# Spiking attention layer with log-distance bias and routed expert feed-forward

A Trainium2 kernel in raw Bass, and a series of changes to it. Each change is traced through the code, then its result is given.

The kernel handles 4096 rows of 256 values as 32 tiles of 128 rows, with one hand-written program per engine and semaphores for every dependence between engines. In the first phase the Scalar engine normalizes each tile into one of four `xn` buffers, TensorE transposes and projects it into PSUM banks, and the Vector engine compares the results with thresholds to make q, k and v spikes. GpSimd raises variances and square sums to the power -0.5, and SP stores each normalized tile, together with its rms factor, in `rows_a`. A second phase forms attention outputs in eight chunks of four tiles and projects them. A last phase gathers routed rows for up to 39 expert slots, runs the up and down products, and scatters the results to `out`.

## The inputs

The reference program's inputs, by name, type and shape:

~~~text
L0_attn_query: float32 [1, 4096, 256]
L0_attn_Wq: float32 [256, 256]
L0_attn_bq: float32 [256]
L0_attn_Wk: float32 [256, 256]
L0_attn_bk: float32 [256]
L0_attn_Wv: float32 [256, 256]
L0_attn_bv: float32 [256]
L0_attn_Wo: float32 [256, 256]
L0_attn_bo: float32 [256]
L0_attn_gq: float32 [256]
L0_attn_betaq: float32 [256]
L0_attn_gk: float32 [256]
L0_attn_betak: float32 [256]
L0_attn_gv: float32 [256]
L0_attn_betav: float32 [256]
L0_attn_go: float32 [256]
L0_attn_betao: float32 [256]
L0_attn_scale: float32 []
L0_ffn_scale: float32 [256]
L0_ffn_centroids: float32 [8, 256]
L0_ffn_up_w: float32 [8, 256, 1024]
L0_ffn_down_w: float32 [8, 512, 256]
~~~

## The kernel

This version passes the check below. Parts that the changes do not touch are left out, as marked.

~~~python
from contextlib import ExitStack
import concourse.bass as bass
from concourse import mybir
ALU = mybir.AluOpType
ACT = mybir.ActivationFunctionType
AX = mybir.AxisListType
F32 = mybir.dt.float32
F32R = mybir.dt.float32r
BF16 = mybir.dt.bfloat16
I32 = mybir.dt.int32
U16 = mybir.dt.uint16
P = 128
N = 4096
D = 256
DC = D // P
NT = N // P
E = 8
HID = 512
HC = HID // P
ST = NT + E - 1
RING = 6
CH = 4
CT = CH * P
NCH = NT // CH
YW = 3 * D + E
ROWA = 2 * D + 2
RA = 12
LN_EPS = 1e-5
RMS_EPS = 1e-6
G_, B_, BETA_, FS_, SCALE_ = 0, 8, 16, 24, 26
NV = 27
C_NEAR, C_TRI, C_PICK, C_SCAN, C_HEAD, C_SUM, C_END = 0, 384, 640, 896, 1024, 1152, 1280
WARM = 6
UP_AT = {7 * u // 4: u for u in range(2 * E)}
DOWN_FREED = {1: (4,), 3: (5,), 5: (0, 6), 7: (1, 2, 3, 7)}
def build(nc, x, wq, wk, wv, wo, vectors, centroids, up_w, down_w, consts, blocks, eye, out):
    with ExitStack() as ctx:
        sem = lambda name: ctx.enter_context(nc.semaphore(name))
        block_arena = [(nc.sbuf_base + 63) // 64 * 64]
        def place(name, shape, dt, at=None):
            size = 4 if dt in (F32, F32R, I32) else 2
            for n in shape[1:]:
                size *= n
            size = (size + 31) // 32 * 32
            if at is None:
                at = block_arena[0]
                block_arena[0] += size
            return nc.alloc_sbuf_tensor_at(name, shape, dt, offset=at), at
# ... lines 49 to 141 left out
        HT = NT // 2
# ... lines 143 to 151 left out
        def over_weights(name, n, shape, dt=F32):
            made = []
            for k in range(n):
                made.append(place(f"{name}{k}", shape, dt, at=over[0])[0])
                over[0] += 4 * shape[1] * (shape[2] if len(shape) > 2 else 1)
            return made
# ... lines 158 to 165 left out
        bank = [ctx.enter_context(nc.psum_tensor(f"bank{k}", [P, 512], F32)) for k in range(8)]
        rows_a = nc.dram_tensor("rows_a", (N, ROWA), F32, kind="Internal").ap()
        rows_s = nc.dram_tensor("rows_s", (N, D), BF16, kind="Internal").ap()
# ... lines 169 to 215 left out
        eht_done, eht_kept, down_done, z_done, g_done, sg_done, o_done = (
            sem("eht_done"), sem("eht_kept"), sem("down_done"), sem("z_done"), sem("g_done"), sem("sg_done"), sem("o_done"))
        def after(eng, s, count):
            if not isinstance(count, int) or count > 0:
                eng.wait_ge(s, count)
        def tile_of(buffer, t):
            return buffer[:, bass.ds(t, 1), :].rearrange("p a n -> p (a n)")
        def chain(eng, s):
            count = [0]
            def step(ins):
                count[0] += 1
                ins.then_inc(s, 1)
                eng.wait_ge(s, count[0])
            return step
        block = ctx.enter_context(nc.Block())
        @block.sync
        def _(sp):
            def load_x(t0, t1, done):
                sp.dma_start(xs[:, t0:t1, :], x[P * t0:P * t1, :].rearrange("(t p) n -> p t n", p=P)).then_inc(done, 16)
            def load_w(p, w):
                sp.dma_start(w_raw[:, p, :, 0:D], w.rearrange("(c p) n -> p c n", p=P)).then_inc(ld_w[p], 16)
# ... lines 237 to 246 left out
            for t in range(NT):
                sp.wait_ge(rms_put, t + 1)
                sp.dma_start(rows_a[t * P:(t + 1) * P, 0:D + 2], xn[t % 4][:, :]).then_inc(row_put[t % 4], 16)
                if t == NT // 2:
                    sp.dma_start(blk_tab[:, :].bitcast(U16), blocks).then_inc(ld_b, 16)
# ... lines 252 to 268 left out
        def _(pe):
# ... lines 270 to 293 left out
                    for oc in range(DC):
                        last = pe.matmul(into[:, ic * D:(ic + 1) * D],
                                         w_raw[:, p, oc, at + ic * P:at + (ic + 1) * P], w_ctr[:, p, oc, :],
                                         start=(oc == 0), stop=(oc == DC - 1))
                last.then_inc(w_turned, 1)
            def turn_centroids():
                pe.wait_ge(ld_c, 16)
                for c in range(DC):
                    pe.transpose(bank[3][:, 32 + E * c:32 + E * c + E], cen_raw[:, c * P:(c + 1) * P], ident[0:E, 0:E])
                pe.wait_ge(cen_scaled, 1)
                for c in range(DC):
                    last = pe.transpose(bank[3][:, E * c:E * c + E], cen_fs[:, 1 + c * P:1 + (c + 1) * P], ident[0:E, 0:E])
                last.then_inc(cen_turned, 1)
            def limits():
                pe.wait_ge(lim_made, 1)
                pe.wait_ge(vec_kept, 1)
                pe.wait_ge(fs_kept, 1)
                for n in range(8):
                    last = pe.matmul(bank[4 + n // 4][:, n % 4 * P:(n % 4 + 1) * P],
                                     ident[0:8, n:n + 1].broadcast_to([8, P]), lim8[:, 3, :], start=True, stop=True)
                last.then_inc(lim_rows, 1)
            def sums():
                pe.wait_ge(vec_kept, 1)
                pe.wait_ge(consts_set, 4)
                pe.matmul(bank[6][:, 8:16], mean_w[:, :], vc[:, B_:B_ + 8], start=True, stop=True)
                pe.wait_ge(sq_cen, 1)
                for c in range(DC):
                    last = pe.matmul(bank[6][:, 0:E], ones32[:, :], small[:, 64 + E * c:64 + E * c + E],
                                     start=(c == 0), stop=(c == DC - 1))
                last.then_inc(cen_summed, 1)
            def output_bias():
                pe.wait_ge(cols_made, 1)
                pe.wait_ge(ny_kept, 2)
                for n in range(DC):
                    for part in range(3):
                        at = 8 * part + 6 + n
                        last = pe.matmul(bank[6][32 * part:32 * part + 32, n * P:(n + 1) * P],
                                         b16[:, at:at + 1].broadcast_to([P, 32]), ident16[:, :], start=True, stop=True)
                last.then_inc(bo_rows, 1)
            def transpose_x(k, i):
                t, s = k + RA * i, k % 2
                pe.wait_ge(xn_done, t + 1)
                if k == 0:
                    pe.wait_ge(vec_kept, 1)
                    pe.wait_ge(cols_set, 2)
                after(pe, lo_done, t)
                for c in range(DC):
                    last = pe.transpose(xt_bank[:, c * P:(c + 1) * P], xn[k % 4][:, 1 + c * P:1 + (c + 1) * P], ident[:, :])
                last.then_inc(xt_done, 1)
            def project(k, i):
                t, s = k + RA * i, k % 2
                if k == 0:
                    pe.wait_ge(w_split, 2)
                pe.wait_ge(lo_done, t + 1)
                for to, c0, c1, done in ((qk_bank[k % 3], 0, 2 * D, qk_done), (v_bank[s], 2 * D, YW, v_done)):
                    if done is qk_done:
                        if k >= 3:
                            pe.wait_ge(spiked, 3 * (t - 2))
                    else:
                        if k == 0:
                            pe.wait_ge(w_split, 3)
                            pe.wait_ge(cen_split, 1)
                            pe.wait_ge(thr_kept, 1)
                        after(pe, dots_done, t - 1)
                    for n, (left, right) in enumerate(((x_hi, w_hi), (x_hi, w_lo), (x_lo, w_hi))):
                        for c in range(DC):
                            last = pe.matmul(to[:, 0:c1 - c0], left[s][:, c, :], right[:, c, c0:c1],
                                             start=(n == 0 and c == 0), stop=(n == 2 and c == DC - 1))
                    last.then_inc(done, 1)
            def accumulate(k, i):
                t = k + RA * i
                if k == 0:
                    pe.wait_ge(b_kept, 1)
                    pe.matmul(bank[6][:, :], zeros16[:, 0:P], zeros16[:, :], start=True, stop=True)
                    pe.wait_ge(w_split, 4)
                    pe.wait_ge(ld_t, 16)
                pe.wait_ge(spiked, 3 * (t + 1))
                after(pe, qt_kept, t)
                for c in range(DC):
                    last = pe.transpose(qt_bank[:, 64 * c:64 * c + 64].bitcast(BF16),
                                        q_sp[:, k % RING, c * P:(c + 1) * P], ident16[:, :])
                last.then_inc(qt_done, 1)
                for c in range(DC):
                    pe.matmul(bank[6][:, c * P:(c + 1) * P], k_sp[:, k % RING, c * P:(c + 1) * P],
                              tile_of(v_sp, t)[:, c * P:(c + 1) * P], start=False, stop=False,
                              skip_group_check=True)
                pe.matmul(bank[6][:, D:2 * D], pick[:, bass.ds(4 * t, P)], tile_of(v_sp, t),
                          start=False, stop=False, skip_group_check=True).then_inc(sums_done, 1)
            def step_a(k, i):
                if k < NT:
                    transpose_x(k, i)
                if 0 <= k - 1 < NT:
                    project(k - 1, i)
                if 0 <= k - 3 < NT:
                    accumulate(k - 3, i)
            centre(0, bank[1])
            turn_centroids()
            centre(1, bank[2])
            step_a(0, 0)
            limits()
            pe.wait_ge(cen_kept, 1)
            centre(2, bank[3])
            sums()
            step_a(1, 0)
            centre(3, bank[7])
            step_a(2, 0)
            output_bias()
            step_a(3, 0)
            with pe.Fori(0, (NT - 8) // RA) as i:
                for k in range(4, 4 + RA):
                    step_a(k, i)
            for k in range(NT - 4, NT + 3):
                step_a(k, 0)
            def attend_near(c, h):
                ps, hs = bank[h], slice(h * P, (h + 1) * P)
                after(pe, at_spiked, DC * (c - 1) + h + 1)
                inside = [(b, side, j) for b in range(CH) for d in (2, 4, 8, 16)
                          for side, j in ((0, CH * c + b - d), (1, CH * c + b + d)) if 0 <= j < NT]
                for n, (b, side, j) in enumerate(inside):
                    pe.matmul(ps[:, b * P:(b + 1) * P], v_sp[:, j, hs], tri[:, side, :],
                              start=(n == 0), stop=False)
                for j in range(max(0, CH * c - 1), min(NT, CH * c + CH + 1)):
                    a, b = max(CH * c, j - 1), min(CH * c + CH, j + 2)
                    pe.matmul(ps[:, (a - CH * c) * P:(b - CH * c) * P], v_sp[:, j, hs],
                              near[:, (a - j + 1) * P:(b - j + 1) * P], start=False, stop=False)
            def attend_sums(c, h):
                ps, hs = bank[h], slice(h * P, (h + 1) * P)
                pe.matmul(ps[:, :], sc16[:, hs], blk_tab[:, c * CT:(c + 1) * CT], start=False, stop=False)
                for part in (m_hi, m_lo):
                    last = pe.matmul(ps[:, :], part[:, hs], q_t[:, c, h, :], start=False,
                                     stop=(part is m_lo))
                last.then_inc(at_done, 1)
            def attend(c):
                for h in range(DC):
                    attend_near(c, h)
                    attend_sums(c, h)
            def project_out(c):
                s = c % 2
                pe.wait_ge(at_spiked, DC * (c + 1))
                for pair in range(2):
                    ps = bank[2 + 2 * s + pair]
                    after(pe, s_made, CH * (c - 2) + 2 * pair + 2)
                    for n in range(2):
                        tl = 2 * pair + n
                        o = ps[:, n * D:(n + 1) * D]
                        for m, w in enumerate((wo_hi, wo_lo)):
                            for h in range(DC):
                                pe.matmul(o, a_sp[s][:, h, tl * P:(tl + 1) * P], w[:, h, :],
                                          start=(m == 0 and h == 0), stop=False)
                        last = pe.matmul(o, b_pick[0:96, :], b_row[0:96, 3 * D:4 * D], start=False, stop=True)
                    last.then_inc(wo_done, 1)
            pe.wait_ge(m_done, 1)
            pe.wait_ge(qt_kept, NT)
            pe.matmul(bank[7][:, 0:D], sum_rows, sc16[:, :], start=True, stop=True).then_inc(sv_done, 1)
            for h in range(DC):
                attend_near(0, h)
            pe.wait_ge(m_done, 2)
            pe.wait_ge(neg_made, 1)
            for c in range(DC):
                cs = slice(c * P, (c + 1) * P)
                pe.matmul(bank[7][:, c:c + 1], m_hi[:, cs], ones16[:, 0:1], start=True, stop=False)
                pe.matmul(bank[7][:, c:c + 1], m_lo[:, cs], ones16[:, 0:1], start=False, stop=False)
                last = pe.matmul(bank[7][:, c:c + 1], sc16[:, cs], neg16[:, 0:1], start=False, stop=True)
            last.then_inc(cvec_done, 1)
            pe.wait_ge(ld_b, 16)
            for h in range(DC):
                attend_sums(0, h)
            pe.wait_ge(hot_done, 1)
            pe.matmul(bank[6][:, 0:NT * E], scan_tri, hot16[:, :, :], start=True, stop=True)
            pe.matmul(bank[6][:, NT * E:2 * NT * E], ones16[:, :], hot16[:, :, :], start=True, stop=True) \
                .then_inc(ranks_done, 1)
# ... lines 465 to 467 left out
            for q in range(2):
                pe.wait_ge(slot_hot, q + 1)
                for n in range(HT):
                    last = pe.matmul(bank[6][:, 0:2 * ST], low_hot[q][:, n, :],
                                     high_id[q][:, n, :, :].rearrange("p a s -> p (a s)"),
                                     start=(q == 0 and n == 0), stop=(q == 1 and n == HT - 1))
            last.then_inc(slots_summed, 1)
            for k in range(4, NCH):
                attend(k)
                project_out(k - 1)
            def turn_rows(k, i):
                s = k + 4 * i
                pe.wait_ge(got_a[k % 4], 16 * (k // 4 + i + 1))
                after(pe, ext_kept, s)
                for c in range(DC):
                    last = pe.transpose(bank[7][:, c * P:(c + 1) * P], row_a[k % 4][:, c * P:(c + 1) * P], ident[:, :])
                last.then_inc(ext_done, 1)
            def turn_hidden(k, i):
                s = k + 4 * i
                if k == 0:
                    pe.wait_ge(slots_made, 1)
                pe.wait_ge(act_done, s + 1)
                after(pe, eht_kept, s)
                for c in range(HC):
                    last = pe.transpose(bank[6][:, c * P:(c + 1) * P], e_h[k % 2][:, c * P:(c + 1) * P], ident[:, :])
                last.then_inc(eht_done, 1)
            def expert_up(k, i, e):
# ... lines 495 to 498 left out
                pe.wait_ge(ext_high, s + 1)
                after(pe, act_done, s)
                hi, lo = (w[:, bass.ds(e, 1), :, :].rearrange("p a c n -> p (a c) n") for w in (up_hi, up_lo))
                for half in (1, 0):
                    for n, (left, w) in enumerate(((e_xh, hi), (e_xh, lo), (e_xl, hi))):
                        if half == 1 and n == 2:
                            pe.wait_ge(ext_kept, s + 1)
                        for c in range(DC):
                            last = pe.matmul(bank[half][:, :], left[k % 2][:, c, :],
                                             w[:, c, half * HID:(half + 1) * HID],
                                             start=(n == 0 and c == 0), stop=(n == 2 and c == DC - 1))
                    last.then_inc(up_done, 1)
            def expert_down(k, i):
# ... lines 512 to 525 left out
            def step_c(k, i):
                if k < ST:
                    e = pe.value_load(expert[0:1, bass.ds(k + 4 * i, 1)], min_val=0, max_val=E - 1)
                    if k > 0:
                        turn_rows(k, i)
                if 0 <= k - 2 < ST:
                    expert_down(k - 2, i)
                if 0 <= k - 1 < ST:
                    turn_hidden(k - 1, i)
                if k < ST:
                    expert_up(k, i, e)
# ... lines 537 to 547 left out
        def _(act):
# ... lines 549 to 556 left out
            def normalize(k, i):
                t = k + RA * i
                act.wait_ge(rstd_done, k // 2 + RA // 2 * i + 1)
                if k < 2:
                    act.wait_ge(x_first, 16)
                else:
                    act.wait_ge(x_loaded, 16 * (k // 4 + RA // 4 * i + 1))
                if k >= 4:
                    act.wait_ge(xt_done, t - 3)
                    act.wait_ge(sq_done, t - 3)
                    act.wait_ge(row_put[k % 4], 16 * (k // 4 + RA // 4 * i))
                act.activation(xn[k % 4][:, 0:D], tile_of(xs, t), ACT.Identity, bias=nmr[:, bass.ds(t, 1)],
                               scale=inv_std[:, bass.ds(t, 1), 0:1].rearrange("p a b -> p (a b)")).then_inc(xn_done, 1)
            def base(p):
                act.wait_ge(ld_w[p], 16)
                for oc in range(DC):
                    act.activation(w_raw[:, p, oc, 1:D], w_raw[:, p, oc, 1:D], ACT.Identity,
                                   bias=w_raw[:, p, oc, 0:1], scale=-1.0).then_inc(w_based, 1)
            def weights_high(p, source):
                act.wait_ge(w_turned, p + 1)
                into = w_hi[:, :, p * D:(p + 1) * D] if p < 3 else wo_hi[:, :, :]
                act.activation(into, source[:, :].rearrange("p (c n) -> p c n", c=DC), ACT.Copy,
                               scale=1.0 if p < 3 else -1.0).then_inc(w_high, 1)
# ... lines 580 to 582 left out
            act.wait_ge(fs_rows, 1)
            act.activation(fs_row[:, :], bank[5][:, 0:D], ACT.Copy).then_inc(fs_kept, 1)
            normalize(0, 0)
            weights_high(0, bank[1])
# ... lines 587 to 589 left out
            def keep_limits():
                act.wait_ge(lim_rows, 1)
                for h in range(2):
                    last = act.activation(thr[:, 512 * h:512 * h + 512], bank[4 + h][:, :], ACT.Copy)
                last.then_inc(thr_kept, 1)
            def keep_output_bias():
                act.wait_ge(bo_rows, 1)
                act.activation(b_row[0:96, 3 * D:4 * D], bank[6][0:96, 0:D], ACT.Copy).then_inc(b_kept, 1)
            def step_a(k, i):
                t, s = k + RA * i, k % 2
                if k < NT:
                    act.wait_ge(xt_done, t + 1)
                    act.activation(x_hi[s][:, :, :], xt_bank[:, 0:D].rearrange("p (c n) -> p c n", c=DC),
                                   ACT.Copy).then_inc(hi_done, 1)
                if k + 1 < NT:
                    normalize(k + 1, i)
                if k >= 1:
                    u, su = t - 1, (k - 1) % 2
                    act.wait_ge(qk_done, u + 1)
                    if k == 1:
                        act.wait_ge(table_read, 1)
                    for n in range(3):
                        if n == 2:
                            act.wait_ge(v_done, u + 1)
                        after(act, squared, 3 * (u - 1) + n + 1)
                        src = qk_bank[(k - 1) % 3][:, n * D:(n + 1) * D] if n < 2 else v_bank[su][:, 0:D]
                        act.activation(junk[n][:, :], src, ACT.Square,
                                       accum_out=tile_of(ss, u)[:, n:n + 1]).then_inc(squared, 1)
                    act.wait_ge(sq_done, u + 1)
                    after(act, nx_done, u)
                    act.activation(junk[3][:, :], sq[su][:, :], ACT.Square,
                                   accum_out=tile_of(dots, u)[:, E:E + 1]).then_inc(nx_done, 1)
# ... lines 622 to 634 left out
            def squares_out(k, i):
                c, s = k + 2 * i, k % 2
                for pair in range(2):
                    act.wait_ge(wo_done, 2 * c + pair + 1)
                    for n in range(2):
                        m = 2 * pair + n
                        after(act, wo_sq, CH * (c - 1) + m + 1)
                        act.activation(junk[m][:, :], bank[2 + 2 * s + pair][:, n * D:(n + 1) * D], ACT.Square,
                                       accum_out=ss_out(c, m)).then_inc(wo_sq, 1)
            def ss_out(c, n):
                return ss[:, bass.ds(c * CH + n, 1), 3:4].rearrange("p a b -> p (a b)")
            def high_parts(e):
                for half in range(DC):
                    if e == E - 1:
                        act.wait_ge(at_done, DC * NCH // 2 * (half + 1))
                    act.activation(up_hi[:, e, half, :], up_raw[:, e, half, :], ACT.Copy,
                                   scale=vc[:, FS_ + half:FS_ + half + 1]).then_inc(up_high, 1)
# ... lines 652 to 662 left out
            def turned_high(k, i):
                s = k + 4 * i
                act.wait_ge(ext_done, s + 1)
                after(act, up_done, 2 * (s - 1))
                act.activation(e_xh[k % 2][:, :, :], bank[7][:, 0:D].rearrange("p (c n) -> p c n", c=DC),
                               ACT.Copy).then_inc(ext_high, 1)
# ... lines 669 to 704 left out
        def _(dve):
            V = nc.vector
# ... lines 707 to 729 left out
            dve.wait_ge(vec_turned, 1)
            V.tensor_copy(vc[:, :], bank[4][:, 0:NV]).then_inc(vec_kept, 1)
            dve.wait_ge(vec_kept, 1)
            gain = vc[:, G_:G_ + 8]
            V.tensor_scalar(w_raw[:, 0:3, :, D:D + 1].rearrange("p a c n -> p (a c) n"), vc[:, B_:B_ + 6].unsqueeze(2),
                            -1.0, None, ALU.mult)
            def stats(k, i, part):
                t, two = k + RA * i, bass.ds(k // 2 * 2 + RA * i, 2)
                m, v = (mv2[:, k % 4 // 2 * 2:k % 4 // 2 * 2 + 2, n] for n in range(2))
                eps, ms = (var_in[:, two, n:n + 1].rearrange("p a b -> p (a b)") for n in range(2))
                if part == 0:
                    if k < 2:
                        dve.wait_ge(x_first, 16)
                    else:
                        dve.wait_ge(x_loaded, 16 * (k // 4 + RA // 4 * i + 1))
                    V.bn_stats(st6[:, k % 4, :], tile_of(xs, t)).then_inc(st_n, 1)
                if part == 1:
                    dve.wait_ge(st_n, t + 1)
                    dve.sem_inc(dve_passed, 1)
                    V.bn_aggr(mv2[:, k % 4, :], st6[:, k % 4, :]).then_inc(aggr_done, 1)
                if part == 2 and k % 2:
                    dve.wait_ge(aggr_done, t + 1)
                    V.tensor_scalar(eps, v, LN_EPS, None, ALU.add).then_inc(var_n, 1)
                    V.tensor_scalar(neg_mean[:, two], m, -1.0, None, ALU.mult)
                if part == 3 and k % 2:
                    dve.wait_ge(var_n, k // 2 + RA // 2 * i + 1)
                    V.reciprocal(inv_var[:, two], eps).then_inc(inv_n, 1)
                if part == 4 and k % 2:
                    dve.wait_ge(inv_n, k // 2 + RA // 2 * i + 1)
                    step_ms(V.tensor_tensor(ms, v, inv_var[:, two], ALU.mult), k, i)
                    V.tensor_scalar(ms, ms, RMS_EPS, None, ALU.add).then_inc(stats_done, 1)
            def step_ms(made, k, i):
                made.then_inc(ms_n, 1)
                dve.wait_ge(ms_n, k // 2 + RA // 2 * i + 1)
            def low_part(k, i):
                t, s = k + RA * i, k % 2
                dve.wait_ge(hi_done, t + 1)
                V.tensor_tensor(x_lo[s][:, :, :], xt_bank[:, 0:D].rearrange("p (c n) -> p c n", c=DC),
                                x_hi[s][:, :, :].bitcast(F32), ALU.subtract).then_inc(lo_done, 1)
            def centred(p):
                dve.wait_ge(sgn_rows, p // 2 + 1)
                V.scalar_tensor_tensor(w_ctr[:, p, :, :],
                                       bank[6 + p // 2][:, p % 2 * D:(p % 2 + 1) * D].unsqueeze(1).broadcast_to([P, DC, D]),
                                       -1.0, ctr[:, :, :], ALU.add, ALU.mult).then_inc(ctr_made, 1)
            def weights_low(p, source):
                dve.wait_ge(w_high, p + 1 if p < 1 else p + 2)
                hi, lo = (w[:, :, p * D:(p + 1) * D] if p < 3 else o[:, :, :] for w, o in ((w_hi, wo_hi), (w_lo, wo_lo)))
                V.scalar_tensor_tensor(lo, source[:, :].rearrange("p (c n) -> p c n", c=DC), 1.0 if p < 3 else -1.0,
                                       hi.bitcast(F32), ALU.mult, ALU.subtract).then_inc(w_split, 1)
# ... lines 779 to 800 left out
            step(V.tensor_copy(small[:, 88:96], bank[6][:, 8:16]))
            V.tensor_copy(ny[:, :], bank[6][:, 0:E]).then_inc(ny_kept, 2)
            def output_bias():
                bm, bc = small[:, 104:108], small[:, 112:120]
                step(V.tensor_scalar(sgn, gain, 0.0, 2.0, ALU.is_ge, ALU.mult))
                step(V.tensor_scalar(sgn, sgn, -1.0, None, ALU.add))
                step(V.tensor_tensor(bm, small[:, 88:96:2], small[:, 89:96:2], ALU.add))
                step(V.tensor_tensor(bc.rearrange("p (a b) -> p a b", b=2),
                                     vc[:, B_:B_ + 8].rearrange("p (a b) -> p a b", b=2),
                                     bm.unsqueeze(2).broadcast_to([P, 4, 2]), ALU.subtract))
                step(V.tensor_tensor(bc, bc, sgn, ALU.mult))
                for part in range(3):
                    last = V.tensor_copy(b16[:, 8 * part:8 * part + 8], bc)
                    if part < 2:
                        step(last)
                        step(V.tensor_tensor(bc, bc, b16[:, 8 * part:8 * part + 8], ALU.subtract))
                last.then_inc(cols_made, 1)
            def put_rms(k, i):
                t = k + RA * i
                dve.wait_ge(xn_done, t + 1)
                V.tensor_copy(xn[k % 4][:, D + 1:D + 2],
                              inv_std[:, bass.ds(t, 1), 1:2].rearrange("p a b -> p (a b)")).then_inc(rms_put, 1)
            def shifts(k, i):
                two = bass.ds(k + 2 + RA * i, 2)
                dve.wait_ge(group_n, k // 2 + 2 + RA // 2 * i)
                V.tensor_tensor(nmr[:, two], inv_std[:, two, 0:1].rearrange("p a b -> p (a b)"), neg_mean[:, two],
                                ALU.mult).then_inc(rstd_done, 1)
            def spikes(k, i, n):
                t, s = k + RA * i, k % 2
                if k == 0 and n == 2:
                    dve.wait_ge(thr_kept, 1)
                r = tile_of(rs, t)
                source = qk_bank[k % 3][:, n * D:(n + 1) * D] if n < 2 else v_bank[s][:, 0:D]
                into = (q_sp[:, k % RING, :], k_sp[:, k % RING, :], tile_of(v_sp, t))[n]
                V.scalar_tensor_tensor(into, source,
                                       r[:, n:n + 1], thr[:, n * D:(n + 1) * D], ALU.mult, ALU.is_ge).then_inc(spiked, 1)
            def keep_dots(k, i):
                V.tensor_copy(tile_of(dots, k + RA * i)[:, 0:E], v_bank[k % 2][:, D:D + E]).then_inc(dots_done, 1)
            def keep_qt(k, i):
                t = k + RA * i
                dve.wait_ge(qt_done, t + 1)
                at = k % CH * P
                V.tensor_copy(q_t[:, bass.ds(k // CH + RA // CH * i, 1), :, at:at + P].rearrange("p a c n -> p (a c) n"),
                              qt_bank[:, 0:P].bitcast(BF16).rearrange("p (c n) -> p c n", c=DC)).then_inc(qt_kept, 1)
            def step_a(k, i, ahead):
                if 0 < k < NT:
                    low_part(k, i)
                if k < NT:
                    put_rms(k, i)
                if ahead:
                    stats(k + 4, i, 0)
                if ahead:
                    stats(k + 4, i, 1)
                if 0 <= k - 2 < NT:
                    dve.wait_ge(rs_done, k - 1 + RA * i)
                for n in range(3):
                    if 0 <= k - 2 < NT:
                        spikes(k - 2, i, (2, 0, 1)[n])
                        if n == 0:
                            keep_dots(k - 2, i)
                    if ahead:
                        stats(k + 4, i, n + 2)
                if k % 2 == 0 and 4 <= k + 2 < NT:
                    shifts(k, i)
                if 0 <= k - 3 < NT:
                    keep_qt(k - 3, i)
            step_a(0, 0, True)
            step_a(1, 0, True)
            output_bias()
            weights_low(3, bank[7])
            step_a(2, 0, True)
            step(V.memset(b_pick[:, :], 0.0))
            for part in range(3):
                last = V.memset(b_pick[32 * part:32 * part + 1, :], 1.0)
            last.then_inc(consts_set, 1)
            step_a(3, 0, True)
            with dve.Fori(0, (NT - 8) // RA) as i:
                for k in range(4, 4 + RA):
                    step_a(k, i, True)
            for k in range(NT - 4, NT + 3):
                step_a(k, 0, False)
            dve.wait_ge(sums_done, NT)
            V.tensor_copy(sc16[:, :], bank[6][:, D:2 * D]).then_inc(m_done, 1)
# ... lines 884 to 894 left out
            A, B, HOT = ra[:, :, :], rb[:, :, :], hot[:, :, :]
            nx, rms = (m.rearrange("p t a -> p (t a)") for m in (dots[:, :, E:E + 1], inv_std[:, :, 1:2]))
            dve.wait_ge(dots_done, NT)
            dve.wait_ge(nx_done, NT)
# ... lines 899 to 911 left out
            def attention_spikes(k, i):
                c, s = k + 2 * i, k % 2
                after(dve, wo_done, 2 * (c - 1))
                for h in range(DC):
                    dve.wait_ge(at_done, DC * c + h + 1)
                    V.tensor_scalar(a_sp[s][:, h, :], bank[h][:, :], scale, thr2[:, h:h + 1], ALU.mult,
                                    ALU.is_ge).then_inc(at_spiked, 1)
# ... lines 919 to 963 left out
            def slot_ids():
                dve.wait_ge(slots_summed, 1)
                step(V.tensor_scalar(slot_f[:, :], bank[6][:, 0:ST], float(N), None, ALU.add))
                V.tensor_tensor(slot_id[:, :], slot_f[:, :], bank[6][:, ST:2 * ST], ALU.add).then_inc(slots_made, 1)
            def output_spikes(k, i):
                c, s = k + 2 * i, k % 2
                if c >= 2:
                    dve.wait_ge(s_put[s], 16 * (c // 2))
                for pair in range(2):
                    dve.wait_ge(wo_rs, 2 * c + pair + 1)
                    for n in range(2):
                        tl = 2 * pair + n
                        V.scalar_tensor_tensor(s_out[s][:, tl, :], bank[2 + 2 * s + pair][:, n * D:(n + 1) * D],
                                               tile_of(rs, c * CH + tl)[:, 3:4], thr[:, 3 * D:4 * D],
                                               ALU.mult, ALU.is_ge).then_inc(s_made, 1)
            def low_part_up(e):
                for half in range(DC):
                    dve.wait_ge(up_high, DC * e + half + 1)
                    last = V.scalar_tensor_tensor(up_lo[:, e, half, :], up_raw[:, e, half, :],
                                                  vc[:, FS_ + half:FS_ + half + 1],
                                                  up_hi[:, e, half, :].bitcast(F32), ALU.mult, ALU.subtract)
                last.then_inc(up_ready, 1)
# ... lines 986 to 994 left out
            def turned_low(k, i):
                s = k + 4 * i
                dve.wait_ge(ext_high, s + 1)
                after(dve, up_done, 2 * (s - 1))
                V.tensor_tensor(e_xl[k % 2][:, :, :], bank[7][:, 0:D].rearrange("p (c n) -> p c n", c=DC),
                                e_xh[k % 2][:, :, :].bitcast(F32), ALU.subtract).then_inc(ext_kept, 1)
# ... lines 1001 to 1003 left out
            def step_c(k, i):
# ... lines 1005 to 1009 left out
                if 0 <= k - 2 < ST:
                    dve.wait_ge(down_done, s - 1)
                    after(dve, sg_done, s - 3)
                    V.tensor_tensor(e_z[b][:, :], bank[2 + b][:, 0:D], row_a[(k - 2) % 4][:, 0:D], ALU.add).then_inc(z_done, 1)
                if 0 <= k - 1 < ST:
                    dve.wait_ge(d_high, s)
                    V.tensor_tensor(d_lo[:, :, :], down_sb[:, bass.ds(e, 1), :, :].rearrange("p a c n -> p (a c) n"),
                                    d_hi[:, :, :].bitcast(F32), ALU.subtract).then_inc(d_low, 1)
                    dve.wait_ge(hid_high, s)
# ... lines 1019 to 1042 left out
        def _(pool):
            G = nc.gpsimd
            step = chain(pool, pool_n)
            def held(s, count):
                after(pool, s, count)
                pool.sem_inc(pool_passed, 1)
            G.memset(eps3[:, :], D * LN_EPS)
            step(G.memset(half_neg[:, :, :], -0.5))
            for k in range(4):
                last = G.memset(xn[k][:, D:D + 1], 1.0)
            last.then_inc(cols_set, 1)
            G.memset(cen_fs[:, D:D + 1], 0.0).then_inc(cols_set, 1)
# ... lines 1055 to 1060 left out
                   allow_small_or_imprecise_dtypes=True).then_inc(tables_made, 1)
            G.iota(tile_base[:, :], [[P, NT]], base=-N, channel_multiplier=0,
                   allow_small_or_imprecise_dtypes=True).then_inc(tables_made, 1)
            G.iota(row_no[:, :], [[0, 1]], base=0, channel_multiplier=1,
                   allow_small_or_imprecise_dtypes=True).then_inc(tables_made, 1)
            G.iota(eidx[:, :], [[1, E]], base=E, channel_multiplier=0,
                   allow_small_or_imprecise_dtypes=True).then_inc(tables_made, 1)
            G.iota(lev[:, :], [[P, NT]], base=0, channel_multiplier=0,
                   allow_small_or_imprecise_dtypes=True).then_inc(tables_made, 1)
            G.iota(tile_no[:, :], [[1, ST]], base=0, channel_multiplier=0,
                   allow_small_or_imprecise_dtypes=True).then_inc(tables_made, 1)
            def inverse_stds(pair):
                held(stats_done, pair + 1)
                two = bass.ds(2 * pair, 2)
                G.tensor_tensor(inv_std[:, two, :], var_in[:, two, :], half_neg[:, :, :], ALU.pow).then_inc(group_n, 1)
                if isinstance(pair, int) and pair < 2:
                    held(group_n, pair + 1)
                    G.tensor_tensor(nmr[:, two], inv_std[:, two, 0:1].rearrange("p a b -> p (a b)"), neg_mean[:, two],
                                    ALU.mult).then_inc(rstd_done, 1)
            def norms(k, i):
                t, s = k + 4 * i, k % 2
                held(squared, 3 * (t + 1))
                held(rs_done, t - 1)
                G.tensor_tensor(pv[:, s, 0:3], tile_of(ss, t)[:, 0:3], eps3[:, :], ALU.add).then_inc(norm_n, 1)
                held(norm_n, t + 1)
                halves = half_neg[:, :, :].rearrange("p a b -> p (a b)")[:, 0:3]
                G.tensor_tensor(tile_of(rs, t)[:, 0:3], pv[:, s, 0:3], halves, ALU.pow).then_inc(rs_done, 1)
            def scaled(k, i):
                t = k + 4 * i
                held(xn_done, t + 1)
                held(nx_done, t - 1)
                G.tensor_tensor(sq[k % 2][:, :], xn[k % 4][:, 0:D], fs_row[:, :], ALU.mult).then_inc(sq_done, 1)
            def step_a(k, i, ahead):
                if k >= 1:
                    norms(k - 1, i)
                if k < NT:
                    scaled(k, i)
                if ahead and k % 2 == 1:
                    inverse_stds(k // 2 + 2 * i + 2)
            for pair in range(2):
                inverse_stds(pair)
            pool.wait_ge(ld_t, 16)
            G.tensor_scalar(neg16[:, :], sum_rows[:, 0:2], -16.0, None, ALU.mult).then_inc(neg_made, 1)
            pool.wait_ge(fs_kept, 1)
            for k in range(4):
                step_a(k, 0, True)
            with pool.Fori(0, NT // 4 - 3) as i:
                for k in range(4, 8):
                    step_a(k, i, True)
            for k in range(NT - 8, NT + 1):
                step_a(k, 0, k < NT - 4)
            def norms_out(k, i):
                c = k + 2 * i
                for pair in range(2):
                    of = lambda buffer: buffer[:, bass.ds(c * CH + 2 * pair, 2), 3:4].rearrange("p a b -> p (a b)")
                    held(wo_sq, CH * c + 2 * pair + 2)
                    held(wo_rs, 2 * c + pair - 1)
                    G.tensor_tensor(pv[:, pair, 0:2], of(ss), eps3[:, 0:2], ALU.add).then_inc(out_n, 1)
                    held(out_n, 2 * c + pair + 1)
                    G.tensor_tensor(of(rs), pv[:, pair, 0:2], half_neg[:, 0, :], ALU.pow).then_inc(wo_rs, 1)
            def gather_a(s):
                after(pool, o_done, s - 3)
                G.indirect_dma_start(row_a[s % 4][:, :], None, rows_a,
                                     bass.IndirectOffsetOnAxis(ap=slot_id[:, s:s + 1], axis=0),
                                     bounds_check=N - 1, oob_is_err=False).then_inc(got_a[s % 4], 16)
            def gather_s(s):
                G.indirect_dma_start(row_s[s % 4][:, :], None, rows_s,
                                     bass.IndirectOffsetOnAxis(ap=slot_id[:, s:s + 1], axis=0),
                                     bounds_check=N - 1, oob_is_err=False).then_inc(got_s[s % 4], 16)
            for c in range(NCH):
# ... lines 1131 to 1148 left out
            def scatter(s):
                pool.wait_ge(o_done, s + 1)
                G.indirect_dma_start(out, bass.IndirectOffsetOnAxis(ap=slot_id[:, s:s + 1], axis=0),
                                     e_o[s % 4][:, :], None, bounds_check=N - 1,
                                     oob_is_err=False).then_inc(sent[s % 4], 16)
# ... lines 1154 to 1161 left out
_NAMES = {"x": "L0_attn_query", "wq": "L0_attn_Wq", "wk": "L0_attn_Wk", "wv": "L0_attn_Wv", "wo": "L0_attn_Wo",
          "centroids": "L0_ffn_centroids", "up_w": "L0_ffn_up_w", "down_w": "L0_ffn_down_w"}
_VECTORS = ["L0_attn_gq", "L0_attn_gk", "L0_attn_gv", "L0_attn_go", "L0_attn_bq", "L0_attn_bk", "L0_attn_bv",
# ... lines 1165 to 1167 left out
    def bias(dist):
        n = dist + 1
        level = 12 - np.floor(np.log2(n)).astype(np.int64)
        return np.where(n >= N - 1, 0, level)
# ... lines 1172 to 1203 left out
def kernel(**inputs):
# ... lines 1205 to 1216 left out
    args = [nc.dram_tensor(f"in_{k}", arrays[k].shape, _mybir.dt.from_np(arrays[k].dtype), kind="ExternalInput").ap()
            for k in order]
    out = nc.dram_tensor("out_x", (N, D), F32, kind="ExternalOutput").ap()
# ... lines 1220 to 1223 left out
~~~

## The check

Each version is built for the chip and then run in the instruction-level simulator with its race detector on. The run must end, and the outputs must be finite and agree with the reference within bounds. A version can fail by a data race (a PSUM bank conflict among them), a semaphore race, a deadlock, NaN or inf, wrong values, a read of memory that it has not written, or a refusal by the build. The simulator fills memory that was never written with NaN and refuses most reads of bytes that still belong to an earlier tile.

## Change 1, to the kernel above

~~~diff
--- before.py
+++ after.py
@@ -845,8 +845,6 @@
             def step_a(k, i, ahead):
                 if 0 < k < NT:
                     low_part(k, i)
-                if k < NT:
-                    put_rms(k, i)
                 if ahead:
                     stats(k + 4, i, 0)
                 if ahead:
@@ -860,8 +858,6 @@
                             keep_dots(k - 2, i)
                     if ahead:
                         stats(k + 4, i, n + 2)
-                if k % 2 == 0 and 4 <= k + 2 < NT:
-                    shifts(k, i)
                 if 0 <= k - 3 < NT:
                     keep_qt(k - 3, i)
             step_a(0, 0, True)
@@ -1073,10 +1069,14 @@
                 held(stats_done, pair + 1)
                 two = bass.ds(2 * pair, 2)
                 G.tensor_tensor(inv_std[:, two, :], var_in[:, two, :], half_neg[:, :, :], ALU.pow).then_inc(group_n, 1)
-                if isinstance(pair, int) and pair < 2:
-                    held(group_n, pair + 1)
-                    G.tensor_tensor(nmr[:, two], inv_std[:, two, 0:1].rearrange("p a b -> p (a b)"), neg_mean[:, two],
-                                    ALU.mult).then_inc(rstd_done, 1)
+                held(group_n, pair + 1)
+                G.tensor_tensor(nmr[:, two], inv_std[:, two, 0:1].rearrange("p a b -> p (a b)"), neg_mean[:, two],
+                                ALU.mult).then_inc(rstd_done, 1)
+            def put_rms(k, i):
+                t = k + 4 * i
+                held(xn_done, t + 1)
+                G.tensor_copy(xn[k % 4][:, D + 1:D + 2],
+                              inv_std[:, bass.ds(t, 1), 1:2].rearrange("p a b -> p (a b)")).then_inc(rms_put, 1)
             def norms(k, i):
                 t, s = k + 4 * i, k % 2
                 held(squared, 3 * (t + 1))
@@ -1087,13 +1087,13 @@
                 G.tensor_tensor(tile_of(rs, t)[:, 0:3], pv[:, s, 0:3], halves, ALU.pow).then_inc(rs_done, 1)
             def scaled(k, i):
                 t = k + 4 * i
-                held(xn_done, t + 1)
                 held(nx_done, t - 1)
                 G.tensor_tensor(sq[k % 2][:, :], xn[k % 4][:, 0:D], fs_row[:, :], ALU.mult).then_inc(sq_done, 1)
             def step_a(k, i, ahead):
                 if k >= 1:
                     norms(k - 1, i)
                 if k < NT:
+                    put_rms(k, i)
                     scaled(k, i)
                 if ahead and k % 2 == 1:
                     inverse_stds(k // 2 + 2 * i + 2)
~~~

The change moves put_rms and the remaining nmr products from the Vector engine to GpSimd, and drops held(xn_done, t + 1) from scaled. Two things are to be checked: whether inverse_stds raises rstd_done for normalize without a circular wait through squared and xn_done, and whether every read of xn[k % 4] in scaled comes after the matching xn_done count.

Tiles 2p and 2p+1 form pair p, and `normalize(2p)` needs `rstd_done` at p+1. From p = 2 on, `inverse_stds` for pair p ends GpSimd's step 2p-3, behind `norms(2p-4)`, which needs `squared` at 3(2p-3), and `put_rms(2p-3)`, which needs `xn_done` at 2p-2. The Scalar engine squares tile 2p-4 in its step 2p-3 and normalizes tile 2p-3 in step 2p-4; `normalize(2p)` comes in step 2p-1. The Scalar engine's `sq_done` wait of 2p-2, in step 2p-2, is met by `scaled(2p-3)`, ahead of `inverse_stds`. `stats_done` at p+1 comes from Vector step 2p-3, whose `rs_done` wait of 2p-4, present from p = 3 on, is met in GpSimd step 2p-4. Each wait leads backwards, so no circle forms. `held(group_n, pair + 1)` puts the product after the pow.

Under `if k < NT:` GpSimd runs `put_rms(k, i)` and then `scaled(k, i)`, both with t = k + 4i. The former's `held(xn_done, t + 1)` stands in the same queue ahead of both. It writes column D+1, while `scaled` reads 0:D. Every such read therefore follows its count.

Verdict: it passes the check.

Result: the version passed the check.

## Change 2, on top of change 1

This one passes the check and is taken as given; a later change starts from it.

~~~diff
--- before.py
+++ after.py
@@ -815,16 +815,6 @@
                         step(last)
                         step(V.tensor_tensor(bc, bc, b16[:, 8 * part:8 * part + 8], ALU.subtract))
                 last.then_inc(cols_made, 1)
-            def put_rms(k, i):
-                t = k + RA * i
-                dve.wait_ge(xn_done, t + 1)
-                V.tensor_copy(xn[k % 4][:, D + 1:D + 2],
-                              inv_std[:, bass.ds(t, 1), 1:2].rearrange("p a b -> p (a b)")).then_inc(rms_put, 1)
-            def shifts(k, i):
-                two = bass.ds(k + 2 + RA * i, 2)
-                dve.wait_ge(group_n, k // 2 + 2 + RA // 2 * i)
-                V.tensor_tensor(nmr[:, two], inv_std[:, two, 0:1].rearrange("p a b -> p (a b)"), neg_mean[:, two],
-                                ALU.mult).then_inc(rstd_done, 1)
             def spikes(k, i, n):
                 t, s = k + RA * i, k % 2
                 if k == 0 and n == 2:
@@ -1087,6 +1077,7 @@
                 G.tensor_tensor(tile_of(rs, t)[:, 0:3], pv[:, s, 0:3], halves, ALU.pow).then_inc(rs_done, 1)
             def scaled(k, i):
                 t = k + 4 * i
+                held(xn_done, t + 1)
                 held(nx_done, t - 1)
                 G.tensor_tensor(sq[k % 2][:, :], xn[k % 4][:, 0:D], fs_row[:, :], ALU.mult).then_inc(sq_done, 1)
             def step_a(k, i, ahead):
~~~

## Change 3, on top of change 2

~~~diff
--- before.py
+++ after.py
@@ -1077,7 +1077,6 @@
                 G.tensor_tensor(tile_of(rs, t)[:, 0:3], pv[:, s, 0:3], halves, ALU.pow).then_inc(rs_done, 1)
             def scaled(k, i):
                 t = k + 4 * i
-                held(xn_done, t + 1)
                 held(nx_done, t - 1)
                 G.tensor_tensor(sq[k % 2][:, :], xn[k % 4][:, 0:D], fs_row[:, :], ALU.mult).then_inc(sq_done, 1)
             def step_a(k, i, ahead):
~~~

The change removes held(xn_done, t + 1) from scaled, leaving the same wait in put_rms, which step_a calls just before it. Two things are to be checked: whether xn[k % 4] holds the normalized tile whenever scaled reads it, and whether no wait depends on the pool_passed increment that the removed held made.

`normalize` of tile t writes `xn[k % 4][:, 0:D]` and raises `xn_done` to t + 1. GpSimd's `step_a` calls `put_rms(k, i)` and then `scaled(k, i)` under one `if k < NT:`, and both compute t = k + 4i. `held(xn_done, t + 1)` in `put_rms` always emits its wait, because t + 1 is at least 1, and GpSimd passes it before it reaches the product in `scaled`. Between the two, `put_rms` writes only column D+1, outside 0:D. The next writer of the buffer, `normalize` of tile t+4, waits for `sq_done` at t + 1, which this `scaled` raises. The buffer holds tile t throughout the read.

The removed `held` also executed `pool.sem_inc(pool_passed, 1)`, once per tile. The waits that remain in `norms`, `put_rms`, `scaled` and `inverse_stds` name `squared`, `rs_done`, `norm_n`, `xn_done`, `nx_done`, `stats_done` and `group_n`. Each of these is raised by a `then_inc` on an instruction that the diff keeps, with counts set by tile or pair numbers. None of them counts how often `held` ran, and no printed line waits on `pool_passed`, so each is met as in the version it starts from.

Verdict: it passes the check.

Result: the version passed the check.

## Change 4, to the kernel above

~~~diff
--- before.py
+++ after.py
@@ -306,8 +306,6 @@
                 last.then_inc(cen_turned, 1)
             def limits():
                 pe.wait_ge(lim_made, 1)
-                pe.wait_ge(vec_kept, 1)
-                pe.wait_ge(fs_kept, 1)
                 for n in range(8):
                     last = pe.matmul(bank[4 + n // 4][:, n % 4 * P:(n % 4 + 1) * P],
                                      ident[0:8, n:n + 1].broadcast_to([8, P]), lim8[:, 3, :], start=True, stop=True)
@@ -323,7 +321,7 @@
                 last.then_inc(cen_summed, 1)
             def output_bias():
                 pe.wait_ge(cols_made, 1)
-                pe.wait_ge(ny_kept, 2)
+                pe.wait_ge(fs_kept, 1)
                 for n in range(DC):
                     for part in range(3):
                         at = 8 * part + 6 + n
~~~

The change removes the vec_kept and fs_kept waits from limits, and makes output_bias wait on fs_kept instead of ny_kept. Two things are to be checked: whether the copy into ny has finished with bank[6] before output_bias's matmuls write there, and whether bank[4] and bank[5] have been read into vc and fs_row before limits overwrites them.

The Vector engine copies `bank[6][:, 0:E]` into `ny` and only later runs `step_a(0, 0, True)`, `step_a(1, 0, True)` and `output_bias()`. That function makes nine `step` calls, each waiting for its own instruction, and its final copy into `b16` raises `cols_made`. TensorE still begins `output_bias` with `pe.wait_ge(cols_made, 1)`. The Trainium skill, "PSUM — Partial Sum Buffer", states that ScalarE and VectorE queues are strict FIFO, so `cols_made` at 1 means that the copy into `ny` is done. The read of `bank[6]` precedes the new writes.

`bank[4][:, 0:NV]` is read into `vc` under `vec_kept`, and `bank[5][:, 0:D]` into `fs_row` under `fs_kept`. TensorE runs `step_a(0, 0)` before `limits()`, and `transpose_x(0, 0)` there waits for `vec_kept` at 1 and `xn_done` at 1. On the Scalar engine `normalize(0, 0)`, which raises `xn_done`, follows the copy into `fs_row`. Both reads are therefore over before `limits` writes, and the `fs_kept` wait in `output_bias` asks for a count already reached, so it cannot block.

Verdict: it passes the check.

Result: the version passed the check.
